# A change to a kernel

A Trainium2 kernel in raw Bass. Each change is traced through the code before it is run; then its result is given, and at the end why.

## The inputs

From the reference program:

~~~python
kernel_name = 'mk_cond_resid_d4_seqx_r4_e90b1c'
~~~

The reference program's inputs, by name, type and shape:

~~~text
x: float32 [128, 64, 1024]
itok_B_8_3872: int32 [128]
itok_B_0_15: int32 [128]
itok_B_6_15: int32 [128]
itok_B_0_2: int32 [128]
L0_cond_log_dt: float32 [64]
L0_cond_C: float32 [64, 64, 2]
L0_cond_log_A_real: float32 [64, 64]
L0_cond_A_imag: float32 [64, 64]
L0_cond_D: float32 [64]
L1_cond_weights: float32 [16, 64, 64]
L2_cond_base_weight: float32 [1024, 1024]
L2_cond_base_bias: float32 [1024]
L2_cond_lora_A_w: float32 [32, 16, 1024]
L2_cond_lora_B_w: float32 [32, 1024, 16]
L3_cond_W: float32 [1024, 1024]
L3_cond_lora_A: float32 [5, 1024, 32]
L3_cond_lora_B_w: float32 [1024, 32]
~~~

## The kernel

This version passes the check below. Parts that the changes do not touch are left out, as marked.

~~~python
import math
import concourse.bass as bass
from concourse import mybir
F32, F32R = mybir.dt.float32, mybir.dt.float32r
I32, U8 = mybir.dt.int32, mybir.dt.uint8
ALU = mybir.AluOpType
ACT = mybir.ActivationFunctionType
B, C, T = 128, 64, 1024
N = 64
P = 128
K8 = T // P
S1 = 16
A2N, R2 = 32, 16
L3N, R3 = 5, 32
AR, LR = A2N * R2, L3N * R3
G = 32
HB = T // 2
TILES = B // 2
KR = 2 * R2 + 2 * R3
# ... lines 20 to 22 left out
TWO_PI = 6.283184
LOG2E = 1.4426950408889634
LN2_HI, LN2_LO = 0.693145751953125, 1.4286068203094172e-06
QT = T // 4
# ... lines 27 to 38 left out
def program(nc, x, steps, cond, adapter, labeler, log_dt, ssm_c, log_a_real, a_imag, ssm_d,
            mix_w, w2, bias2, lora2_a, lora2_b, w3, lora3_a, lora3_b, out):
    base = (nc.sbuf_base + 63) // 64 * 64
    def at(name, shape, dtype, offset):
        size = math.prod(shape[1:]) * mybir.dt.size(dtype)
        assert base + offset + size <= LAYOUT_END, (name, base + offset + size)
        return nc.alloc_sbuf_tensor_at(name, shape, dtype, offset=base + offset), (offset + size + 31) // 32 * 32
    def f(ap):
        return ap.bitcast(F32)
# ... lines 48 to 61 left out
            raws.append(at(f"raw{start}_{i}", [P, HB], F32, o_w[i] + 4 * start)[0])
    ident, o = at("ident", [P, P], F32, o_fixed)
# ... lines 64 to 69 stand in the diff
    staged, o = [], o_st
    for i in range(2):
        t, o = at(f"staged{i}", [P, 2, K8, P], F32R, o)
# ... lines 73 to 79 stand in the diff
    phase, o = at("phase", [P, 6], F32, o)
# ... lines 81 to 87 stand in the diff
        t, o = at(name, [parts, cols], dtype, o)
        return t
    logs, exps = nat("logs", N + 1), nat("exps", N + 1)
    e_k, e_f, e_q, e_2k = (nat(f"e_{n}", N + 1) for n in "kfqs")
    e_i = nat("e_i", N + 1, I32)
# ... lines 93 to 113 stand in the diff
        p2[i], o = at(f"p2_{i}", [P, K8, P], F32, o)
    b2raw, o_b2 = at("b2raw", [P, K8, 3 * P], F32, o)
    b2_out, o = at("b2_out", [P, 2, T], F32R, o_b2)
# ... lines 117 to 123 stand in the diff
    fac_w, o_fac_t = at("fac_w", [P, C, G], F32, o_fac_w)
# ... lines 125 to 132 stand in the diff
        p2_late.append(t)
    assert o <= o_fac_t
    toep_raw, xt, ut, dt, toep, utf, tri = [], [], [], [], [], [], []
    o = o_rest
# ... lines 137 to 143 stand in the diff
                ("ut", ut, [P, 2, K8, P], F32R), ("dt", dt, [P, 2, 2, P], F32R), ("utf", utf, [P, 3, P], F32),
# ... lines 145 to 182 left out
    kern_d = nc.dram_tensor("kern_d", [C, T + P], F32).ap()
    x1_d = nc.dram_tensor("x1_d", [B, C, T], F32).ap()
    b2_d = nc.dram_tensor("b2_d", [A2N, R2, 2, T], F32).ap()
# ... lines 186 to 197 stand in the diff
    STAGED = [("d0", p2[0]), ("d4", p2[4])] + [(f"b2_{m}", b2raw[:, :, m * P:(m + 1) * P]) for m in range(3)] + [
        ("d1", p2[1]), ("d5", p2[5]), ("d2", p2[2]), ("d6", p2[6]), ("d3", p2_late[0]), ("d7", p2_late[1]), ("b2_3", b2raw3)]
    def target(name):
        return ps[ORDER[J[name]][1]]
    def done(name):
# ... lines 203 to 213 stand in the diff
    consts = sem("consts")
    chain = sem("chain")
    pchain = sem("pchain")
    base_ready = sem("base_ready")
    trig_in, trig_out = sem("trig_in"), sem("trig_out")
    part_ready = sem("part_ready")
    fac_sum, fac_mid = sem("fac_sum"), sem("fac_mid")
    fac_turns, fac_decay = sem("fac_turns"), sem("fac_decay")
# ... lines 222 to 236 stand in the diff
            eng.wait_ge(semaphore, value)
# ... lines 238 to 251 left out
    with nc.Block() as block:
        @block.sync
        def _(sp):
# ... lines 255 to 285 stand in the diff
            sp.wait_ge(job_free, freed("c"))
            sp.dma_start(c_d[0:AR].rearrange("(m p) n -> p m n", p=P), c_out[:]).then_inc(c_stored, 16)
            sp.dma_start(c_d[AR:AR + 1], c_row[:]).then_inc(c_stored, 16)
            sp.wait_ge(split_const, 4)
            sp.dma_start(row_d.unsqueeze(0), f(b2_out[0:1])).then_inc(const_stored, 16)
            sp.dma_start(b3_d, f(b2_out[B3_ROWS])).then_inc(const_stored, 16)
            sp.wait_ge(kern_ready, 1)
            sp.dma_start(kern_d[:, 0:T].rearrange("h (q r) -> q h r", q=G), kern[:]).then_inc(kern_stored, 16)
# ... lines 294 to 301 stand in the diff
                sp.dma_start(xt[u][:], x[:, bass.ds(4 * k + u, 1), :].squeeze(1)).then_inc(x_in[u], 16)
# ... lines 303 to 338 left out
                sp.wait_ge(x1_stored[u], 16 * GROUPS)
# ... lines 340 to 346 stand in the diff
            made = [0]
            def const(ins):
                made[0] += 1
                ins.then_inc(consts, 1)
                pool.wait_ge(consts, made[0])
# ... lines 352 to 372 stand in the diff
                ins.then_inc(pchain, 1)
                pool.wait_ge(pchain, steps_done[0])
            tt = nc.gpsimd.tensor_tensor
# ... lines 376 to 416 stand in the diff
                stage_low(n)
# ... lines 418 to 445 left out
            for half in range(2):
                rows = slice(C * half, C * half + C)
                link(tt(mix[rows], mix[rows], ident[rows, C * half:C * half + C].unsqueeze(1).to_broadcast([C, S1, C]), ALU.add))
        @block.scalar
        def _(act):
            copy = nc.scalar.activation
            def trig(to, scale, bias):
# ... lines 453 to 469 stand in the diff
                    act.wait_ge(job_done, done(STAGED[n - 2][0]))
                copy(staged[n % 2][:, 0], of[:], ACT.Copy).then_inc(staged_hi, 1)
            def lower_high(i):
                act.wait_ge(job_done, done(f"d{i}"))
                copy(quadrant(i, 0, M1), target(f"d{i}")[:, 0:HB], ACT.Copy).then_inc(d_hi, 1)
            def upper_high(i):
                t = target(f"d{i + 4}")
                act.wait_ge(job_done, done(f"d{i + 4}"))
                copy(quadrant(i, 0, M2), t[:, 0:HB], ACT.Copy).then_inc(d_hi, 1)
                act.wait_ge(d_raw, 4 * i + 3)
                copy(plain(i, 0, M3), t[:, HB:T], ACT.Copy).then_inc(d_hi, 1)
                copy(quadrant(i, 0, M5), raw_m5[i][:], ACT.Copy).then_inc(d_hi, 1)
                copy(plain(i, 0, M6), raw_m6[i][:], ACT.Copy).then_inc(d_hi, 1)
                copy(plain(i, 0, M7), raw_m7[i][:], ACT.Copy).then_inc(d_hi, 1)
                act.wait_ge(d_raw, 4 * i + 4)
                copy(quadrant(i, 0, M4), raw_m4[i][:], ACT.Copy).then_inc(d_hi, 1)
# ... lines 486 to 528 stand in the diff
            stage_high(8)
# ... lines 530 to 536 stand in the diff
            stage_high(10)
            act.wait_ge(staged_lo, 11)
            act.wait_ge(kern_stored, 32)
# ... lines 540 to 565 left out
        def _(dve):
            count = [0]
            def link(ins):
                count[0] += 1
                ins.then_inc(chain, 1)
# ... lines 571 to 578 stand in the diff
                link(ts(k, k, 127.0, None, ALU.min))
                link(stt(r, k, -LN2_HI, z, ALU.mult, ALU.add))
# ... lines 581 to 584 left out
                link(ts(ki, k, 127.0, None, ALU.add))
# ... lines 586 to 591 stand in the diff
            link(ts(decay[:], ar, step_time, -1.0, ALU.mult, ALU.mult))
            link(ts(angle[:], aim[:], step_time, None, ALU.mult))
            link(ts(turns[:], angle[:], 1.0 / (2 * math.pi), None, ALU.mult))
# ... lines 595 to 618 stand in the diff
            link(nc.vector.reciprocal(den[:], den[:]))
# ... lines 620 to 641 left out
            link(tt(both(3), twice(tmp), twice(tmp2), ALU.add))
# ... lines 643 to 662 stand in the diff
            def lower_low(i):
                t = target(f"d{i}")
                dve.wait_ge(job_done, done(f"d{i}"))
                nc.vector.tensor_copy(raw_m7[i][:], t[:, HB:T]).then_inc(d_raw, 1)
                dve.wait_ge(d_hi, 7 * i + 1)
                tt(quadrant(i, 1, M1), t[:, 0:HB], f(quadrant(i, 0, M1)), ALU.subtract)
                dve.wait_ge(d_raw, 4 * i + 1)
                tt(raw_m5[i][:], raw_m7[i][:], t[:, 0:HB], ALU.subtract).then_inc(job_free, 1)
            def upper_low(i):
                t = target(f"d{i + 4}")
                dve.wait_ge(job_done, done(f"d{i + 4}"))
                dve.wait_ge(job_free, freed(f"d{i}"))
                tt(raw_m6[i][:], t[:, HB:T], raw_m5[i][:], ALU.subtract).then_inc(d_raw, 1)
                tt(raw_m7[i][:], t[:, HB:T], raw_m7[i][:], ALU.subtract).then_inc(d_raw, 1)
                dve.wait_ge(d_raw, 4 * i + 3)
                dve.wait_ge(d_hi, 7 * i + 2)
                tt(raw_m4[i][:], t[:, 0:HB], raw_m6[i][:], ALU.subtract).then_inc(d_raw, 1)
                tt(quadrant(i, 1, M2), t[:, 0:HB], f(quadrant(i, 0, M2)), ALU.subtract)
                dve.wait_ge(d_hi, 7 * i + 3)
                tt(plain(i, 1, M3), t[:, HB:T], f(plain(i, 0, M3)), ALU.subtract).then_inc(job_free, 1)
# ... lines 683 to 691 left out
            def b2_low(m, to):
# ... lines 693 to 702 stand in the diff
            dve.wait_ge(job_done, done("a3a"))
            for h in range(2):
                nc.vector.tensor_copy(lora3_out[:, :, 3 * h:3 * h + 3, :].rearrange("p l c r -> p c l r"),
                                      target("a3a")[:, h * HB:h * HB + 3 * LR].rearrange("p (c l r) -> p c l r", c=3, l=L3N)
                                      ).then_inc(chain if h == 0 else job_free, 1)
            count[0] += 1
# ... lines 709 to 714 stand in the diff
            dve.wait_ge(fac_mid, 1)
# ... lines 716 to 719 left out
            dve.wait_ge(fac_turns, 2)
# ... lines 721 to 727 left out
            dve.wait_ge(job_done, done("c"))
            link(nc.vector.tensor_copy(c_out[:, 0:3], t[:, 0:3 * LR].rearrange("p (m n) -> p m n", m=3)))
            link(nc.vector.tensor_copy(c_out[:, 3], t[:, HB:HB + LR]))
# ... lines 731 to 745 stand in the diff
                                      target(f"k{i}")[0:G, :].rearrange("q (h r) -> q h r", r=G)).then_inc(job_free, 1)
# ... lines 747 to 765 stand in the diff
            dve.wait_ge(staged_lo, 11)
            dve.wait_ge(kern_stored, 32)
# ... lines 768 to 770 left out
            def transposed_low(k, u):
# ... lines 772 to 778 left out
                tt(udiff[:], ps[0][:, 0:QT].rearrange("p (i b) -> p i b", i=2), utf[u % 2][:, 0:2], ALU.subtract).then_inc(diff_ready, 1)
                dve.wait_ge(dt_hi, h + 1)
                tt(dt[u % 2][:, 1], udiff[:], f(dt[u % 2][:, 0]), ALU.subtract).then_inc(dt_lo, 1)
            def masked(k, u):
                h = 4 * k + u
                y, shared = ps[2 + u % 2], ps[1][:, (u % 2) * HB:(u % 2) * HB + QT]
# ... lines 785 to 791 stand in the diff
                tt(y[:, HB + QT:T], y[:, HB + QT:T], shared_in[:], ALU.subtract).then_inc(unfold_done, 1)
                dve.wait_ge(unfold_done, h + 1)
                dve.sem_inc(mask_begun, 1)
                nc.vector.copy_predicated(xt[u][:, HB:T], mask[:, HB:T], y[:, HB:T]).then_inc(x1_ready, 1)
# ... lines 796 to 809 left out
        def _(pe):
            mm = nc.tensor.matmul
            PASSES = ((0, 0), (0, 1), (1, 0))
            def job(name):
                j, to = J[name], ORDER[J[name]][1]
                users = [n for n, t in ORDER[:j] if t == to]
                if users and users[-1] == "par":
                    pe.wait_ge(part_ready, 1)
                elif users:
                    pe.wait_ge(job_free, freed(users[-1]))
                return ps[to]
# ... lines 821 to 825 left out
            def split_job(name, between=None):
                n = stages.index(name)
                t = job(name)
                pe.wait_ge(staged_lo, n + 1)
                for half in range(2):
                    cols = slice(half * HB, (half + 1) * HB)
                    for c in range(K8):
                        for a, b in PASSES:
                            ins = mm(t[:, cols], staged[n % 2][:, a, c, :], p3[:, c, b, cols],
                                     start=c == a == b == 0, stop=c == K8 - 1 and a == 1)
                    if half == 0 and between is not None:
                        between()
                ins.then_inc(job_done, 1)
            def chunk_of(t, n, c):
                for half in range(2):
                    cols = slice(half * HB, (half + 1) * HB)
                    for a, b in PASSES:
# ... lines 843 to 873 stand in the diff
                    n = i - first
# ... lines 875 to 884 stand in the diff
                            lambda c: a3raw[:, c, :])
# ... lines 886 to 899 stand in the diff
                for h in range(C // 2):
# ... lines 901 to 915 stand in the diff
                pe.wait_ge(x_in[u], 16 * k + 16)
# ... lines 917 to 921 left out
            def convolve(k, u):
# ... lines 923 to 941 left out
                for i in range(half_t):
                    to = HB if i >= 2 else HB + QT
# ... lines 944 to 994 left out
        sem(n) for n in ("h_part", "hrow_ready", "turned", "hc_ready", "adapted", "hs_hi", "hs_lo"))
# ... lines 996 to 1006 left out
    def h_table(half, m):
        start = (half * 4 + m) * WIDE + H_AT[m]
        cols = weights[:, :, start:start + KR]
# ... lines 1010 to 1025 left out
    with nc.Block() as block:
        @block.sync
        def _(sp):
            def load_x1(n, v):
                sp.dma_start(x1_in[v][:], x1_rows[bass.ds(2 * n + v, 1)].squeeze(0)).then_inc(x1_landed[v], 16)
            def load_c(v, a, l):
                for b in range(2):
                    rows = slice(b * (R2 + R3), b * (R2 + R3) + R2)
                    cols = bass.ds(l[b] * R3, R3)
                    sp.dma_start(c_gath[v][rows, H3], c_adapters[bass.ds(a[b], 1), :, cols].squeeze(0)).then_inc(c_landed[v], 16)
                    sp.dma_start(c_gath[v][KS + b:KS + b + 1, H3], c_d[AR:AR + 1, cols]).then_inc(c_landed[v], 16)
            def load_stack(v, a):
                for b in range(2):
                    row = b * (R2 + R3)
# ... lines 1040 to 1263 left out
        def _(pe):
            mm = nc.tensor.matmul
            PASSES = ((0, 0), (0, 1), (1, 0))
            QUARTERS = ((0, 0), (1, 0), (1, 1), (0, 1))
            def quarter(n, q):
                v, half = QUARTERS[q]
# ... lines 1270 to 1277 left out
            def turn(n, v):
# ... lines 1279 to 1285 left out
            def product(operand, m, shared, own, chunks, is_wide):
                for i in chunks:
                    for a, b in PASSES:
                        first, end = i == a == b == 0, i == K4 - 1 and a == 1
# ... lines 1290 to 1361 left out
            over_pairs(pe, pair)
# ... lines 1363 to 1376 stand in the diff
    program(nc, *args)
    r = run_bass_kernel_spmd(nc, [arrays], core_ids=[0])
    return r.results[0]["out_0"]
~~~

## The check

Each version is built for the chip and then run in the instruction-level simulator with its race detector on. The run must end, and the outputs must be finite and agree with the reference within bounds. A version can fail by a data race, a semaphore race, a deadlock, NaN or inf, wrong values, a read of memory that it has not written, or a refusal by the build. The simulator fills memory that was never written with NaN and refuses most reads of bytes that still belong to an earlier tile.

## Change 1, to the kernel above

~~~diff
--- before.py
+++ after.py
@@ -64,6 +64,7 @@
     index, o = at("index", [1, 3 * B], I32, o)
     mix, o_mask = at("mix", [P, S1, C], F32, o)
     b3t, _ = at("b3t", [P, T], F32, o)
+    waste = b3t
     mask, o_x = at("mask", [P, T], U8, o_mask)
     B3_ROWS = slice(2 * R2, KS)
     p3, o_st = at("p3", [P, K8, 2, T], F32R, o_x)
@@ -73,7 +74,6 @@
         staged.append(t)
     o_rest = o
     a3raw, o = at("a3raw", [P, K8, LR], F32, o)
-    b3_raw, o = at("b3_raw", [P, K8, R3], F32, o)
     b2raw3, o = at("b2raw3", [P, K8, P], F32, o)
     part, o = at("part", [P, 4, C], F32, o)
     grid, o = at("grid", [P, 2, G], F32, o)
@@ -81,7 +81,7 @@
     last, o = at("last", [G, 1], F32, o)
     dcol, o = at("dcol", [G, C], F32, o)
     bias_col, o = at("bias_col", [P, K8], F32, o)
-    bias_p3, o = at("bias_p3", [P, K8], F32, o)
+    ones, o = at("ones", [P, 1], F32, o)
     o = o_w[0]
     def nat(name, cols, dtype=F32, parts=C):
         nonlocal o
@@ -93,21 +93,20 @@
     aim, cri = nat("aim", N), nat("cri", 2 * N)
     decay, angle, em1, turns, frac, sin1, sinh, cosm1, zr, zi, den, nr, ni, tmp, tmp2 = (
         nat(f"n_{n}", N) for n in range(15))
-    par = nat("par", 4 * 2 * N)
     lens_i, lens = nat("lens_i", 1, I32, P), nat("lens", 1, parts=P)
-    bias8 = nat("bias8", P, parts=K8)
     zero = nat("zero", P)
     ramp = nat("ramp", T, parts=P)
-    waste = nat("waste", T, parts=P)
     assert o <= o_w[1]
     p2, o = [None] * K8, o_w[1]
     for i in (1, 5):
         p2[i], o = at(f"p2_{i}", [P, K8, P], F32, o)
-    lora_a_raw, o_c = at("lora_a_raw", [P, AR // P, T], F32, o)
+    o_c = o
     for i in (0, 4, 3, 7):
         p2[i], o = at(f"p2_{i}", [P, K8, P], F32, o)
+    b3_in, o = at("b3_in", [P, T], F32, o)
     c_out, o = at("c_out", [P, AR // P, LR], F32, o_c)
     c_row, o = at("c_row", [1, LR], F32, o)
+    par, o = at("par", [C, 4 * 2 * N], F32, o_c + 4 * (4 * K8 * P + T))
     assert o <= o_w[2]
     o = o_w[2]
     for i in (2, 6):
@@ -117,7 +116,7 @@
     lora3_out, _ = at("lora3_out", [P, L3N, K8, R3], F32, o_b2)
     o_late = o_w[4 - 1] + 4 * BLOCK - 4 * K8 * T
     assert o <= o_late
-    w3_raw, o = at("w3_raw", [P, K8, T], F32, o_late)
+    p3_raw, o = at("p3_raw", [P, K8, T], F32, o_late)
     assert o == o_fixed
     fac_u, o_fac_v = at("fac_u", [P, C, G], F32, o_late)
     fac_v, o_fac_w = at("fac_v", [P, C, G], F32, o_fac_v)
@@ -125,8 +124,6 @@
     fac_t, o = at("fac_t", [P, C, G], F32, o_fac_t)
     kern, _ = at("kern", [G, C, G], F32, o_fac_t)
     assert o <= o_fixed
-    lora2_out, o = at("lora2_out", [P, A2N, K8, R2], F32, o_late)
-    assert o <= o_fac_w
     p2_late, o = [], o_fac_w
     for i in (3, 7):
         t, o = at(f"p2_late{i}", [P, K8, P], F32, o)
@@ -137,7 +134,7 @@
     for name, to, shape, dtype in (("toep_raw0", toep_raw, [P, TOEP + TFOLD], F32), ("xt0", xt, [P, T], F32)):
         t, o = at(name, shape, dtype, o)
         to.append(t)
-    assert o <= o_rest + 4 * (K8 * LR + K8 * R3 + K8 * P)
+    assert o <= o_rest + 4 * (K8 * LR + K8 * P) + 4 * 4 * C
     o = o_x
     for i in range(2):
         for name, to, shape, dtype in (
@@ -186,12 +183,12 @@
     c_d = nc.dram_tensor("c_d", [AR + 1, LR], F32).ap()
     b3_d = nc.dram_tensor("b3_d", [R3, 2, T], F32).ap()
     row_d = nc.dram_tensor("row_d", [2, T], F32).ap()
-    a2_d = nc.dram_tensor("a2_d", [A2N, P, K8 * R2], F32).ap()
+    a2_d = lora2_a
     a3_d = nc.dram_tensor("a3_d", [L3N, P, K8 * R3], F32).ap()
-    ORDER = [(f"t{i}", 1 + i % 3) for i in range(K8)] + [
-        ("d0", 0), ("par", 1), ("d4", 3), ("a3a", 2), ("a3b", 1), ("b2_0", 0), ("b2_1", 3), ("b2_2", 2),
-        ("c", 1), ("row", 0), ("b3", 3), ("k0", 2), ("k1", 1), ("la0", 0), ("la1", 3), ("la2", 2), ("la3", 1),
-        ("d1", 0), ("d5", 3), ("d2", 2), ("d6", 0), ("d3", 1), ("d7", 2), ("b2_3", 3)]
+    ORDER = [
+        ("d0", 0), ("d4", 3), ("a3a", 2), ("a3b", 1), ("par", 0), ("b2_0", 3), ("b2_1", 2), ("b2_2", 1),
+        ("c", 0), ("row", 3), ("d1", 2), ("d5", 1), ("k0", 0), ("k1", 3),
+        ("d2", 2), ("d6", 0), ("d3", 1), ("d7", 2), ("b2_3", 3)]
     J = {name: j for j, (name, _) in enumerate(ORDER)}
     JOBS = len(ORDER)
     BLOCKS = (0, 4, 1, 5, 2, 6, 3, 7)
@@ -203,11 +200,11 @@
         return J[name] + 1
     def freed(name):
         return J[name] + 1 if J[name] < J["par"] else J[name]
-    SMALL, LATER = 3, 8
-    CONSTS = 7 + 12 + 1
+    SMALL, LATER = 3, 7
+    CONSTS = 7 + 1 + 12 + 1
     sem = nc.alloc_semaphore
-    in_small, in_later, in_la, in_b2, in_b2_3, in_a3, in_b3, in_mix = (
-        sem(f"in_{n}") for n in ("small", "later", "la", "b2", "b2_3", "a3", "b3", "mix"))
+    in_small, in_later, in_b2, in_b2_3, in_a3, in_b3, in_mix = (
+        sem(f"in_{n}") for n in ("small", "later", "b2", "b2_3", "a3", "b3", "mix"))
     in_w3 = [sem(f"in_w3_{i}") for i in range(K8)]
     in_w2 = [sem(f"in_w2_{i}") for i in range(K8)]
     in_late = [sem(f"in_late{i}") for i in range(2)]
@@ -222,15 +219,17 @@
     fac_arg, fac_sin, fac_exp = sem("fac_arg"), sem("fac_sin"), sem("fac_exp")
     factors = sem("factors")
     w3_ready, p2_ready = sem("w3_ready"), sem("p2_ready")
-    job_done, job_hi = sem("job_done"), sem("job_hi")
+    job_done = sem("job_done")
+    p3_hi, p3_lo = sem("p3_hi"), sem("p3_lo")
     job_free = sem("job_free")
     d_hi, d_raw = sem("d_hi"), sem("d_raw")
     staged_hi, staged_lo = sem("staged_hi"), sem("staged_lo")
     kern_ready, kern_stored = sem("kern_ready"), sem("kern_stored")
+    nat_done, biased = sem("nat_done"), sem("biased")
     split_const, const_stored = sem("split_const"), sem("const_stored")
     bias_ready = sem("bias_ready")
     b2_hi, b2_stored = sem("b2_hi"), sem("b2_stored")
-    c_stored, a2_stored, a3_stored = sem("c_stored"), sem("a2_stored"), sem("a3_stored")
+    c_stored, a3_stored = sem("c_stored"), sem("a3_stored")
     p3_part = sem("p3_part")
     def ready(eng, semaphore, value):
         if not isinstance(value, int) or value > 0:
@@ -255,31 +254,22 @@
             for to, of in ((logs[:, 0:N], log_a_real), (logs[:, N:N + 1], log_dt.unsqueeze(1)), (aim[:], a_imag)):
                 sp.dma_start(to, of).then_inc(in_small, 16)
             def load_p2(to, i, landed):
-                cols = slice(i * P, (i + 1) * P)
-                sp.dma_start(to[:], w2.rearrange("(c p) t -> p c t", p=P)[:, :, cols]).then_inc(landed, 16)
-            for i in range(K8):
-                cols = slice(i * P, (i + 1) * P)
-                sp.dma_start(w3_raw[:, :, cols], w3.rearrange("(c p) d -> p c d", p=P)[:, :, cols]).then_inc(in_w3[i], 16)
-                if i == 1:
-                    load_p2(p2[0], 0, in_w2[0])
-                    sp.wait_ge(consts, 7)
-                    sp.dma_start(kern_d[:, T:T + P], zero[:]).then_inc(kern_stored, 16)
-            for i in BLOCKS[1:]:
+                sp.dma_start(to[:], w2[i].rearrange("p (c t) -> p c t", c=K8)).then_inc(landed, 16)
+            load_p2(p2[0], 0, in_w2[0])
+            for c in range(K8):
+                sp.dma_start(p3_raw[:, c], w3[:, c * T:(c + 1) * T]).then_inc(in_w3[c], 16)
+            load_p2(p2[4], 4, in_w2[4])
+            sp.dma_start(a3raw[:], lora3_a.rearrange("p (c n) -> p c n", c=K8)).then_inc(in_a3, 16)
+            for i in BLOCKS[2:]:
                 load_p2(p2[i], i, in_w2[i])
-            for c in range(K8):
-                sp.dma_start(a3raw[:, c, :].rearrange("p (l r) -> p l r", r=R3),
-                             lora3_a.rearrange("l (c p) r -> c p l r", p=P)[c]).then_inc(in_a3, 16)
-            b2_in = lora2_b.rearrange("a (c p) r -> c p a r", p=P)
-            split = 3 * P // R2
-            for c in range(K8):
-                sp.dma_start(b2raw[:, c, :].rearrange("p (a r) -> p a r", r=R2), b2_in[c, :, 0:split]).then_inc(in_b2, 16)
-            for c in range(K8):
-                sp.dma_start(b2raw3[:, c, :].rearrange("p (a r) -> p a r", r=R2), b2_in[c, :, split:A2N]).then_inc(in_b2_3, 16)
-            sp.dma_start(b3_raw[:], lora3_b.rearrange("(c p) r -> p c r", p=P)).then_inc(in_b3, 16)
+            split = K8 * 3 * P
+            sp.dma_start(b2raw[:], lora2_b[:, 0:split].rearrange("p (c n) -> p c n", c=K8)).then_inc(in_b2, 16)
+            sp.dma_start(b2raw3[:], lora2_b[:, split:].rearrange("p (c n) -> p c n", c=K8)).then_inc(in_b2_3, 16)
+            sp.dma_start(b3_in[B3_ROWS], lora3_b).then_inc(in_b3, 16)
+            sp.wait_ge(consts, CONSTS)
+            sp.dma_start(kern_d[:, T:T + P], zero[:]).then_inc(kern_stored, 16)
             sp.wait_ge(job_free, freed("a3b"))
             sp.dma_start(a3_d.rearrange("l p n -> p l n"), lora3_out[:].rearrange("p l c r -> p l (c r)")).then_inc(a3_stored, 16)
-            sp.wait_ge(job_done, done("a3b"))
-            sp.dma_start(lora_a_raw[:], lora2_a.rearrange("(c a) r t -> (a r) c t", c=AR // P)).then_inc(in_la, 16)
             for m in range(3):
                 sp.wait_ge(job_free, freed(f"b2_{m}"))
                 sp.dma_start(b2_rows[m * P:(m + 1) * P], f(b2_out[:])).then_inc(b2_stored, 16)
@@ -294,8 +284,6 @@
             sp.wait_ge(job_done, done("k1"))
             for v in range(2):
                 load_p2(p2_late[v], (3, 7)[v], in_late[v])
-            sp.wait_ge(job_free, freed("la3"))
-            sp.dma_start(a2_d.rearrange("a p n -> p a n"), lora2_out[:].rearrange("p a c r -> p a (c r)")).then_inc(a2_stored, 16)
             def load_x(k, u):
                 if not isinstance(k, int) or k > 0:
                     sp.wait_ge(x1_stored[u], 16 * k)
@@ -340,7 +328,6 @@
             sp.wait_ge(b2_stored, 16 * (AR // P))
             sp.wait_ge(c_stored, 32)
             sp.wait_ge(const_stored, 32)
-            sp.wait_ge(a2_stored, 16)
             sp.wait_ge(a3_stored, 16)
         @block.gpsimd
         def _(pool):
@@ -352,21 +339,23 @@
             const(nc.gpsimd.memset(ident[:], 0.0))
             const(nc.gpsimd.affine_select(ident[:], ident[:], pattern=[[-1, P]], base=0, channel_multiplier=1,
                                           compare_op=ALU.not_equal, fill=1.0))
-            const(nc.gpsimd.iota(grid[:, 0, :], pattern=[[-G, G]], base=G * (G - 1), channel_multiplier=0,
-                                 allow_small_or_imprecise_dtypes=True))
-            const(nc.gpsimd.iota(grid[:, 1, :], pattern=[[-1, G]], base=G - 1, channel_multiplier=0,
-                                 allow_small_or_imprecise_dtypes=True))
-            const(nc.gpsimd.memset(last[:], 0.0))
-            const(nc.gpsimd.affine_select(last[:], last[:], pattern=[[0, 1]], base=1 - G, channel_multiplier=1,
-                                          compare_op=ALU.not_equal, fill=1.0))
-            const(nc.gpsimd.memset(zero[:], 0.0))
-            for half, turns3 in enumerate(((0.25, 0.5, 0.25), (0.5, 0.75, 0.0))):
-                for j, turn in enumerate(turns3):
-                    const(nc.gpsimd.memset(phase[64 * half:64 * half + 64, j:j + 1], turn))
-                    const(nc.gpsimd.memset(phase[64 * half:64 * half + 64, 3 + j:4 + j], turn * TWO_PI))
-            const(nc.gpsimd.iota(ramp[:], pattern=[[1, T]], base=0, channel_multiplier=0,
-                                 allow_small_or_imprecise_dtypes=True))
-            assert made[0] == CONSTS
+            def later_consts():
+                const(nc.gpsimd.iota(grid[:, 0, :], pattern=[[-G, G]], base=G * (G - 1), channel_multiplier=0,
+                                     allow_small_or_imprecise_dtypes=True))
+                const(nc.gpsimd.iota(grid[:, 1, :], pattern=[[-1, G]], base=G - 1, channel_multiplier=0,
+                                     allow_small_or_imprecise_dtypes=True))
+                const(nc.gpsimd.memset(last[:], 0.0))
+                const(nc.gpsimd.affine_select(last[:], last[:], pattern=[[0, 1]], base=1 - G, channel_multiplier=1,
+                                              compare_op=ALU.not_equal, fill=1.0))
+                const(nc.gpsimd.memset(zero[:], 0.0))
+                const(nc.gpsimd.memset(ones[:], 1.0))
+                for half, turns3 in enumerate(((0.25, 0.5, 0.25), (0.5, 0.75, 0.0))):
+                    for j, turn in enumerate(turns3):
+                        const(nc.gpsimd.memset(phase[64 * half:64 * half + 64, j:j + 1], turn))
+                        const(nc.gpsimd.memset(phase[64 * half:64 * half + 64, 3 + j:4 + j], turn * TWO_PI))
+                const(nc.gpsimd.iota(ramp[:], pattern=[[1, T]], base=0, channel_multiplier=0,
+                                     allow_small_or_imprecise_dtypes=True))
+                assert made[0] == CONSTS
             steps_done = [0]
             def link(ins):
                 steps_done[0] += 1
@@ -376,41 +365,49 @@
             def stage_low(n):
                 pool.wait_ge(staged_hi, n + 1)
                 tt(staged[n % 2][:, 1], STAGED[n][1][:], f(staged[n % 2][:, 0]), ALU.subtract).then_inc(staged_lo, 1)
-            def w3_identity(i):
+            def p3_identity(i):
                 pool.wait_ge(in_w3[i], 16)
-                block_of = w3_raw[:, i, i * P:(i + 1) * P]
+                block_of = p3_raw[:, i, i * P:(i + 1) * P]
                 tt(block_of, block_of, ident[:], ALU.add).then_inc(w3_ready, 1)
             def p2_identity(to, i, landed):
                 pool.wait_ge(landed, 16)
                 tt(to[:, i, :], to[:, i, :], ident[:], ALU.add).then_inc(p2_ready, 1)
-            for i in range(K8):
-                w3_identity(i)
-                if i == 1:
-                    p2_identity(p2[0], 0, in_w2[0])
-                if i == 2:
-                    stage_low(0)
-            for i in BLOCKS[1:]:
+            p2_identity(p2[0], 0, in_w2[0])
+            p3_identity(0)
+            stage_low(0)
+            for i in range(1, K8):
+                p3_identity(i)
+            p2_identity(p2[4], 4, in_w2[4])
+            later_consts()
+            stage_low(1)
+            for i in BLOCKS[2:]:
                 p2_identity(p2[i], i, in_w2[i])
-                if i == 1:
-                    stage_low(1)
             def across(j):
                 return part[:, j, :].unsqueeze(2).to_broadcast([P, C, G])
             def steps_of(j):
                 return grid[:, j, :].unsqueeze(1).to_broadcast([P, C, G])
+            pool.wait_ge(biased, 2)
+            link(tt(waste[:], p3_raw[:, 0, :], p3_raw[:, 1, :], ALU.add))
+            for c in range(2, K8):
+                pool.wait_ge(biased, c + 1)
+                ins = tt(waste[:], waste[:], p3_raw[:, c, :], ALU.add)
+                if c < K8 - 1:
+                    link(ins)
+            ins.then_inc(bias_ready, 1)
+            stage_low(2)
+            stage_low(3)
             pool.wait_ge(part_ready, 1)
+            pool.wait_ge(p3_lo, K8)
             pool.wait_ge(bias_ready, 1)
-            pool.wait_ge(job_done, done("t7"))
             tt(fac_v[:], across(1), steps_of(0), ALU.mult).then_inc(fac_turns, 1)
             tt(fac_t[:], across(0), steps_of(0), ALU.mult).then_inc(fac_decay, 1)
-            stage_low(2)
             pool.wait_ge(fac_exp, 1)
             pool.wait_ge(fac_sin, 1)
             link(tt(fac_u[:], fac_u[:], fac_t[:], ALU.mult))
+            stage_low(4)
             tt(fac_u[:], fac_u[:], across(2), ALU.mult).then_inc(fac_sum, 1)
-            stage_low(3)
             pool.wait_ge(fac_arg, 2)
             tt(fac_v[:], across(1), steps_of(1), ALU.mult).then_inc(fac_turns, 1)
-            stage_low(4)
             pool.wait_ge(fac_mid, 1)
             tt(fac_t[:], across(0), steps_of(1), ALU.mult).then_inc(fac_decay, 1)
             for n in range(5, len(STAGED)):
@@ -453,17 +450,16 @@
                 nc.scalar.activation(to, to, ACT.Sin, scale=scale, bias=bias).then_inc(fac_sin, 1)
             for to, of in ((cri[:], ssm_c.rearrange("h n c -> h (n c)")), (lens_i[:], steps.unsqueeze(1)),
                            (dcol[:], ssm_d.unsqueeze(0).to_broadcast([G, C])),
-                           (bias8[:], bias2.rearrange("(c p) -> c p", p=P)),
+                           (bias_col[:], bias2),
                            (index[:, 0:B], cond.unsqueeze(0)), (index[:, B:2 * B], adapter.unsqueeze(0)),
-                           (index[:, 2 * B:3 * B], labeler.unsqueeze(0)),
-                           (b3t[:], bias2.unsqueeze(0).to_broadcast([P, T]))):
+                           (index[:, 2 * B:3 * B], labeler.unsqueeze(0))):
                 act.dma_start(to, of).then_inc(in_later, 16)
             def stage_high(n):
                 name, of = STAGED[n]
                 if name == "b2_3":
-                    act.wait_ge(in_b2_3, 16 * K8)
+                    act.wait_ge(in_b2_3, 16)
                 elif name[0] == "b":
-                    act.wait_ge(in_b2, 16 * K8)
+                    act.wait_ge(in_b2, 16)
                 else:
                     act.wait_ge(p2_ready, (1, 2, 0, 0, 0, 3, 4, 5, 6, 9, 10)[n])
                 if n >= 2:
@@ -486,43 +482,46 @@
             def b2_high(m, to):
                 act.wait_ge(job_done, done(f"b2_{m}"))
                 copy(to[:, 0], target(f"b2_{m}"), ACT.Copy).then_inc(b2_hi, 1)
+            stage_high(0)
             for i in range(K8):
-                act.wait_ge(job_done, done(f"t{i}"))
-                copy(p3[:, i, 0, :], target(f"t{i}"), ACT.Copy).then_inc(job_hi, 1)
-                if i == 0:
-                    act.wait_ge(trig_in, 1)
-                    nc.scalar.activation(sin1[:], frac[:], ACT.Sin, scale=TWO_PI).then_inc(trig_out, 1)
-                    nc.scalar.activation(sinh[:], frac[:], ACT.Sin, scale=TWO_PI / 2).then_inc(trig_out, 1)
-                if i == 1:
-                    stage_high(0)
+                act.wait_ge(w3_ready, i + 1)
+                copy(p3[:, i, 0, :], p3_raw[:, i, :], ACT.Copy).then_inc(p3_hi, 1)
             stage_high(1)
+            act.wait_ge(trig_in, 1)
+            nc.scalar.activation(sin1[:], frac[:], ACT.Sin, scale=TWO_PI).then_inc(trig_out, 1)
+            nc.scalar.activation(sinh[:], frac[:], ACT.Sin, scale=TWO_PI / 2).then_inc(trig_out, 1)
+            act.wait_ge(in_later, 16 * LATER)
+            for i in range(K8):
+                act.wait_ge(p3_lo, i + 1)
+                nc.scalar.activation(p3_raw[:, i, :], p3_raw[:, i, :], ACT.Identity, scale=bias_col[:, i:i + 1]).then_inc(biased, 1)
             act.wait_ge(kern_stored, 16)
-            act.wait_ge(part_ready, 1)
-            act.wait_ge(bias_ready, 1)
+            act.wait_ge(nat_done, 1)
             lower_high(0)
+            upper_high(0)
+            stage_high(2)
+            stage_high(3)
             act.wait_ge(fac_decay, 1)
             nc.scalar.activation(fac_t[:], fac_t[:], ACT.Exp).then_inc(fac_exp, 1)
             act.wait_ge(fac_arg, 1)
             trig(fac_u[:], -TWO_PI, phase[:, 3:4])
-            stage_high(2)
             act.wait_ge(fac_arg, 2)
             trig(fac_w[:], -TWO_PI, phase[:, 4:5])
-            upper_high(0)
-            stage_high(3)
             act.wait_ge(a3_stored, 16)
             b2_high(0, b2_out)
             stage_high(4)
+            act.wait_ge(b2_stored, 16)
+            b2_high(1, b2_out)
+            stage_high(5)
             act.wait_ge(fac_decay, 2)
             nc.scalar.activation(fac_t[:], fac_t[:], ACT.Exp).then_inc(fac_exp, 1)
             act.wait_ge(fac_arg, 3)
             trig(fac_w[:], -TWO_PI, phase[:, 5:6])
-            for m in (1, 2):
-                act.wait_ge(job_done, done(f"b2_{m}"))
-                act.wait_ge(b2_stored, 16 * m)
-                b2_high(m, b2_out)
-                stage_high(m + 4)
+            act.wait_ge(b2_stored, 32)
+            b2_high(2, b2_out)
+            stage_high(6)
             act.wait_ge(staged_lo, 7)
             act.wait_ge(c_stored, 32)
+            act.wait_ge(split_const, 4)
             lower_high(1)
             stage_high(7)
             upper_high(1)
@@ -530,7 +529,6 @@
             act.wait_ge(staged_lo, 9)
             act.wait_ge(b2_stored, 48)
             act.wait_ge(const_stored, 32)
-            act.wait_ge(a2_stored, 16)
             lower_high(2)
             stage_high(9)
             upper_high(2)
@@ -571,8 +569,8 @@
                 dve.wait_ge(chain, count[0])
             tt, ts, stt = nc.vector.tensor_tensor, nc.vector.tensor_scalar, nc.vector.scalar_tensor_tensor
             def p3_low(i):
-                dve.wait_ge(job_hi, i + 1)
-                tt(p3[:, i, 1, :], target(f"t{i}"), f(p3[:, i, 0, :]), ALU.subtract).then_inc(job_free, 1)
+                dve.wait_ge(p3_hi, i + 1)
+                tt(p3[:, i, 1, :], p3_raw[:, i, :], f(p3[:, i, 0, :]), ALU.subtract).then_inc(p3_lo, 1)
             def exp_parts(z, k, r, q, two_k, ki):
                 link(ts(k, z, LOG2E, ROUND, ALU.mult, ALU.add))
                 link(ts(k, k, ROUND, -126.0, ALU.subtract, ALU.max))
@@ -586,6 +584,8 @@
                 link(ts(two_k.bitcast(I32), ki, 23, None, ALU.logical_shift_left))
             dve.wait_ge(in_small, 16 * SMALL)
             exp_parts(logs[:], e_k[:], e_f[:], e_q[:], e_2k[:], e_i[:])
+            for i in range(K8):
+                p3_low(i)
             link(tt(e_q[:], e_q[:], e_2k[:], ALU.mult))
             link(tt(exps[:], e_q[:], e_2k[:], ALU.add))
             ar, step_time = exps[:, 0:N], exps[:, N:N + 1]
@@ -595,24 +595,16 @@
             link(ts(tmp[:], turns[:], ROUND, ROUND, ALU.add, ALU.subtract))
             dve.wait_ge(chain, count[0])
             tt(frac[:], turns[:], tmp[:], ALU.subtract).then_inc(trig_in, 1)
-            p3_low(0)
-            p3_low(1)
             exp_parts(decay[:], e_k[:, 0:N], e_f[:, 0:N], e_q[:, 0:N], e_2k[:, 0:N], e_i[:, 0:N])
             link(tt(e_q[:, 0:N], e_q[:, 0:N], e_2k[:, 0:N], ALU.mult))
             link(ts(e_f[:, 0:N], e_2k[:, 0:N], 1.0, None, ALU.subtract))
             link(tt(em1[:], e_q[:, 0:N], e_f[:, 0:N], ALU.add))
-            p3_low(2)
-            p3_low(3)
-            p3_low(4)
             dve.wait_ge(trig_out, 2)
             link(tt(tmp[:], sinh[:], sinh[:], ALU.mult))
             link(ts(cosm1[:], tmp[:], -2.0, None, ALU.mult))
             link(stt(zr[:], cosm1[:], 1.0, em1[:], ALU.add, ALU.mult))
             link(tt(zr[:], zr[:], cosm1[:], ALU.add))
             link(stt(zi[:], em1[:], 1.0, sin1[:], ALU.add, ALU.mult))
-            p3_low(5)
-            p3_low(6)
-            p3_low(7)
             link(tt(tmp[:], ar, ar, ALU.mult))
             link(tt(den[:], aim[:], aim[:], ALU.mult))
             link(tt(den[:], den[:], tmp[:], ALU.add))
@@ -643,20 +635,7 @@
             nc.vector.tensor_copy(lens[:], lens_i[:]).then_inc(base_ready, 1)
             dve.wait_ge(base_ready, 1)
             dve.wait_ge(consts, CONSTS)
-            link(ts(mask[:], ramp[:], lens[:], None, ALU.is_lt))
-            mask_made = count[0]
-            def bias_products(first, end):
-                for c in range(first, end):
-                    link(nc.vector.tensor_tensor_reduce(out=waste[:], in0=w3_raw[:, c, :], in1=b3t[:], scale=1.0, scalar=0.0,
-                                                        op0=ALU.mult, op1=ALU.add, accum_out=bias_p3[:, c:c + 1]))
-            dve.wait_ge(w3_ready, K8)
-            bias_products(0, 2)
-            dve.wait_ge(job_done, done("par"))
-            t = target("par")
-            link(nc.vector.tensor_copy(part[:], t[:, 0:4 * C].rearrange("p (j h) -> p j h", j=4)))
-            nc.vector.tensor_copy(bias_col[:], t[:, 4 * C:4 * C + K8]).then_inc(part_ready, 1)
-            bias_products(2, K8)
-            nc.vector.memset(waste[:, 0:1], 0.0).then_inc(bias_ready, 1)
+            ts(mask[:], ramp[:], lens[:], None, ALU.is_lt).then_inc(nat_done, 1)
             def reduced(to, of, j):
                 link(ts(to, of, phase[:, j:j + 1], ROUND, ALU.add, ALU.add))
                 stt(to, to, ROUND, of, ALU.subtract, ALU.subtract).then_inc(fac_arg, 1)
@@ -693,10 +672,8 @@
                 dve.wait_ge(b2_hi, m + 1)
                 tt(to[:, 1], target(f"b2_{m}"), f(to[:, 0]), ALU.subtract).then_inc(job_free, 1)
             dve.wait_ge(kern_stored, 16)
+            dve.wait_ge(nat_done, 1)
             lower_low(0)
-            dve.wait_ge(fac_turns, 1)
-            reduced(fac_u[:], fac_v[:], 0)
-            reduced(fac_w[:], fac_v[:], 1)
             upper_low(0)
             def across(j):
                 return part[:, j, :].unsqueeze(2).to_broadcast([P, C, G])
@@ -709,6 +686,12 @@
             dve.wait_ge(job_done, done("a3b"))
             nc.vector.tensor_copy(lora3_out[:, :, 6:8, :].rearrange("p l c r -> p c l r"),
                                   target("a3b")[:, 0:2 * LR].rearrange("p (c l r) -> p c l r", c=2, l=L3N)).then_inc(job_free, 1)
+            dve.wait_ge(job_done, done("par"))
+            nc.vector.tensor_copy(part[:], target("par")[:, 0:4 * C].rearrange("p (j h) -> p j h", j=4)).then_inc(part_ready, 1)
+            dve.wait_ge(part_ready, 1)
+            dve.wait_ge(fac_turns, 1)
+            reduced(fac_u[:], fac_v[:], 0)
+            reduced(fac_w[:], fac_v[:], 1)
             dve.wait_ge(fac_exp, 1)
             dve.wait_ge(fac_sin, 2)
             tt(fac_w[:], fac_w[:], fac_t[:], ALU.mult).then_inc(fac_mid, 1)
@@ -731,15 +714,19 @@
             nc.vector.tensor_copy(c_row[:], t[0:1, HB + LR:HB + 2 * LR]).then_inc(job_free, 1)
             dve.wait_ge(job_done, done("row"))
             nc.vector.tensor_copy(b3t[0:1], target("row")[0:1, :]).then_inc(job_free, 1)
-            dve.wait_ge(job_done, done("b3"))
-            ts(b3t[B3_ROWS], target("b3")[0:R3, :], 0.5, None, ALU.mult).then_inc(job_free, 1)
-            dve.wait_ge(job_free, freed("b3"))
+            dve.wait_ge(in_b3, 16)
+            link(ts(b3_in[B3_ROWS], b3_in[B3_ROWS], 0.5, None, ALU.mult))
+            dve.wait_ge(job_free, freed("row"))
             dve.wait_ge(b2_stored, 48)
-            for rows in (slice(0, 1), B3_ROWS):
-                nc.vector.tensor_copy(b2_out[rows, 0], b3t[rows]).then_inc(split_const, 1)
+            for rows, of in ((slice(0, 1), b3t), (B3_ROWS, b3_in)):
+                nc.vector.tensor_copy(b2_out[rows, 0], of[rows]).then_inc(split_const, 1)
             dve.wait_ge(split_const, 2)
-            for rows in (slice(0, 1), B3_ROWS):
-                tt(b2_out[rows, 1], b3t[rows], f(b2_out[rows, 0]), ALU.subtract).then_inc(split_const, 1)
+            for rows, of in ((slice(0, 1), b3t), (B3_ROWS, b3_in)):
+                tt(b2_out[rows, 1], of[rows], f(b2_out[rows, 0]), ALU.subtract).then_inc(split_const, 1)
+            dve.wait_ge(staged_lo, 7)
+            dve.wait_ge(c_stored, 32)
+            lower_low(1)
+            upper_low(1)
             for i in range(2):
                 dve.wait_ge(job_done, done(f"k{i}"))
                 nc.vector.tensor_copy(kern[:, i * C // 2:(i + 1) * C // 2, :],
@@ -747,19 +734,10 @@
             dve.wait_ge(job_free, freed("k1"))
             link(ts(dcol[:], dcol[:], 1.0, last[:], ALU.add, ALU.mult))
             tt(kern[:, :, G - 1], kern[:, :, G - 1], dcol[:], ALU.add).then_inc(kern_ready, 1)
-            for i in range(4):
-                dve.wait_ge(job_done, done(f"la{i}"))
-                nc.vector.tensor_copy(lora2_out[:, :, 2 * i:2 * i + 2, :].rearrange("p a c r -> p c a r"),
-                                      target(f"la{i}").rearrange("p (c a r) -> p c a r", c=2, a=A2N)).then_inc(job_free, 1)
-            dve.wait_ge(staged_lo, 7)
-            dve.wait_ge(c_stored, 32)
-            lower_low(1)
-            upper_low(1)
             sums_low(0)
             sums_low(1)
             dve.wait_ge(staged_lo, 9)
             dve.wait_ge(const_stored, 32)
-            dve.wait_ge(a2_stored, 16)
             lower_low(2)
             upper_low(2)
             sums_low(2)
@@ -785,7 +763,7 @@
                 dve.wait_ge(conv_done, h + 1)
                 ready(dve, unfold_done, h)
                 nc.vector.tensor_copy(shared_in[:], shared).then_inc(shared_out, 1)
-                dve.wait_ge(chain, mask_made)
+                dve.wait_ge(nat_done, 1)
                 nc.vector.copy_predicated(xt[u][:, 0:HB], mask[:, 0:HB], y[:, 0:HB])
                 dve.wait_ge(shared_out, h + 1)
                 tt(y[:, HB:HB + QT], y[:, HB:HB + QT], shared_in[:], ALU.add)
@@ -843,31 +821,20 @@
                         ins = mm(t[:, cols], staged[n % 2][:, a, c, :], p3[:, c, b, cols],
                                  start=c == a == b == 0, stop=c == K8 - 1 and a == 1)
                 return ins
-            def transpose_w3(i):
-                t = job(f"t{i}")
-                pe.wait_ge(w3_ready, i + 1)
-                for c in range(K8):
-                    ins = nc.tensor.transpose(t[:, c * P:(c + 1) * P], w3_raw[:, c, i * P:(i + 1) * P], ident[:])
-                ins.then_inc(job_done, 1)
-            for i in range(3):
-                transpose_w3(i)
             for c in range(K8):
-                if c + 3 < K8:
-                    transpose_w3(c + 3)
-                pe.wait_ge(job_free, freed(f"t{c}"))
+                pe.wait_ge(p3_lo, c + 1)
                 pe.wait_ge(staged_lo, 1)
-                ins = chunk_of(target("d0"), 0, c)
+                ins = chunk_of(job("d0"), 0, c)
             ins.then_inc(job_done, 1)
             def parameters():
                 t = job("par")
                 pe.wait_ge(base_ready, 1)
-                pe.wait_ge(in_later, 16 * LATER)
                 for q in range(4):
-                    nc.tensor.transpose(t[:, q * C:(q + 1) * C], par[:, q * 2 * N:(q + 1) * 2 * N], ident[0:C, 0:C])
-                nc.tensor.transpose(t[:, 4 * C:4 * C + K8], bias8[:], ident[0:K8, 0:K8]).then_inc(job_done, 1)
-            split_job("d4", between=parameters)
+                    ins = nc.tensor.transpose(t[:, q * C:(q + 1) * C], par[:, q * 2 * N:(q + 1) * 2 * N], ident[0:C, 0:C])
+                ins.then_inc(job_done, 1)
+            split_job("d4")
             pe.wait_ge(p2_ready, K8)
-            pe.wait_ge(in_a3, 16 * K8)
+            pe.wait_ge(in_a3, 16)
             for name, first, end in (("a3a", 0, 6), ("a3b", 6, 8)):
                 t = job(name)
                 for i in range(first, end):
@@ -875,10 +842,12 @@
                     start = n // 3 * HB + n % 3 * LR
                     ins = over_chunks(t[:, start:start + LR], lambda c: p2[i][:, c, :], lambda c: a3raw[:, c, :])
                 ins.then_inc(job_done, 1)
+            parameters()
             for m in range(3):
                 split_job(f"b2_{m}")
             t = job("c")
-            pe.wait_ge(in_b2_3, 16 * K8)
+            pe.wait_ge(in_later, 16 * LATER)
+            pe.wait_ge(in_b2_3, 16)
             for m in range(4):
                 start = m // 3 * HB + m % 3 * LR
                 over_chunks(t[:, start:start + LR], lambda c: b2raw3[:, c, :] if m == 3 else b2raw[:, c, m * P:(m + 1) * P],
@@ -886,14 +855,12 @@
             over_chunks(t[0:1, HB + LR:HB + 2 * LR], lambda c: bias_col[:, c:c + 1], lambda c: a3raw[:, c, :]).then_inc(job_done, 1)
             t = job("row")
             pe.wait_ge(bias_ready, 1)
-            for c in range(K8):
-                ins = mm(t[0:1, c * P:(c + 1) * P], bias_p3[:, c:c + 1], ident[:], start=True, stop=True)
+            for half in range(2):
+                cols = slice(half * HB, (half + 1) * HB)
+                ins = mm(t[0:1, cols], ones[:], waste[:, cols], start=True, stop=True)
             ins.then_inc(job_done, 1)
-            t = job("b3")
-            pe.wait_ge(in_b3, 16)
-            for c in range(K8):
-                ins = nc.tensor.transpose(t[0:R3, c * P:(c + 1) * P], b3_raw[:, c, :], ident[:])
-            ins.then_inc(job_done, 1)
+            for name in ("d1", "d5"):
+                split_job(name)
             pe.wait_ge(factors, 1)
             for q in range(2):
                 t = job(f"k{q}")
@@ -901,15 +868,7 @@
                     c = q * C // 2 + h
                     ins = mm(t[0:G, h * G:(h + 1) * G], fac_u[:, c, :], fac_v[:, c, :], start=True, stop=True)
                 ins.then_inc(job_done, 1)
-            pe.wait_ge(in_la, 16)
-            for q in range(4):
-                t = job(f"la{q}")
-                for i in range(2 * q, 2 * q + 2):
-                    for c in range(AR // P):
-                        to = i % 2 * HB + c * P
-                        ins = nc.tensor.transpose(t[:, to:to + P], lora_a_raw[:, c, i * P:(i + 1) * P], ident[:])
-                ins.then_inc(job_done, 1)
-            for name in ("d1", "d5", "d2", "d6", "d3", "d7"):
+            for name in ("d2", "d6", "d3", "d7"):
                 split_job(name)
             def transpose_x(k, u):
                 h = 4 * k + u
@@ -1363,14 +1322,26 @@
 _INS = ["x", "itok_B_8_3872", "itok_B_0_15", "itok_B_6_15", "itok_B_0_2", "L0_cond_log_dt", "L0_cond_C",
         "L0_cond_log_A_real", "L0_cond_A_imag", "L0_cond_D", "L1_cond_weights", "L2_cond_base_weight",
         "L2_cond_base_bias", "L2_cond_lora_A_w", "L2_cond_lora_B_w", "L3_cond_W", "L3_cond_lora_A", "L3_cond_lora_B_w"]
+def _packed(np, a, split):
+    return np.concatenate([a[:, :, :split].reshape(len(a), -1), a[:, :, split:].reshape(len(a), -1)], axis=1)
 def kernel(**inputs):
     import numpy as np
     from concourse import bacc
     from concourse.bass_utils import run_bass_kernel_spmd
     nc = bacc.Bacc("TRN2", target_bir_lowering=False, num_devices=1, dynamic_dma_scratch_size=1024)
+    layouts = {
+        "L2_cond_base_weight": lambda w: w.reshape(8, 128, 8, 128).transpose(2, 1, 0, 3).reshape(8, 128, 1024),
+        "L2_cond_base_bias": lambda b: b.reshape(8, 128).T,
+        "L2_cond_lora_A_w": lambda a: a.reshape(32, 16, 8, 128).transpose(0, 3, 2, 1).reshape(32, 128, 128),
+        "L2_cond_lora_B_w": lambda b: _packed(np, b.reshape(32, 8, 128, 16).transpose(2, 1, 0, 3).reshape(128, 8, 512), 384),
+        "L3_cond_W": lambda w: w.reshape(1024, 8, 128).transpose(2, 1, 0).reshape(128, 8192),
+        "L3_cond_lora_A": lambda a: a.reshape(5, 8, 128, 32).transpose(2, 1, 0, 3).reshape(128, 1280),
+        "L3_cond_lora_B_w": lambda b: b.T,
+    }
     arrays, args = {}, []
     for name in _INS:
-        a = np.ascontiguousarray(inputs[name])
+        a = np.asarray(inputs[name])
+        a = np.ascontiguousarray(layouts[name](a) if name in layouts else a)
         arrays[f"in_{name}"] = a
         args.append(nc.dram_tensor(f"in_{name}", a.shape, mybir.dt.from_np(a.dtype), kind="ExternalInput").ap())
     args.append(nc.dram_tensor("out_0", (B, C, T), F32, kind="ExternalOutput").ap())
~~~

### Trace

1. Hunks in order.
- `waste` becomes `b3t`. `b3_raw`, `bias8`, `lora_a_raw` and `lora2_out` go. `ones` replaces `bias_p3`. `b3_in` and `par` move into the `o_w[1]` region; `w3_raw` becomes `p3_raw`.
- The toep/xt0 bound is rewritten and `a2_d` becomes an input. `ORDER` loses t*, b3 and la*, and moves par, d1 and d5.
- LATER is 7 and CONSTS gains 1. New semaphores are `p3_hi`, `p3_lo`, `nat_done` and `biased`.
- SP loads packed layouts. Pool gets `later_consts` and the bias sum. ACT and DVE are reordered, PE drops its weight transposes, and the host packs the arrays.

2. Space. From `o_w[1]`: p2_1 and p2_5 take 8192, giving `o_c`. Four p2 take 16384 and `b3_in` 4096. `par` starts at `o_c + 4*(4096+1024)` = +20480, exactly the end of `b3_in`, and is 2048 long. The end is 8192+20480+2048 = 30720. Is 4·BLOCK at least that? BLOCK is not printed. The passing assert `o <= o_late` holds 8192+12288+8192 = 28672 past `o_w[2]` below `o_w[3]+4·BLOCK-32768`. With evenly spaced regions this gives 8·BLOCK ≥ 61440, so 4·BLOCK ≥ 30720, and `par` fits. The rest bound was 1280+256+1024 floats and is now 1280+1024+256, unchanged at 10240 bytes.

3. Host layouts. W3 becomes `[p, c, d] = W[d, 128c+p]`, which is what the removed transposes put into `p3[:, c]`. The identity lands at column 128i+p of chunk i, right. W2: `transpose(2,1,0,3)` gives [i,p,c,t], the old slice. lora2_a gives [a,p,(c r)], the old `a2_d`. lora2_b is [p,c,512] cut at 384, and 8·384 = 3072 equals `split`. lora3_a gives [p,c,(l r)]; lora3_b.T is [32,1024] for partitions 32 to 63. Bias is [128,8] for `bias_col`. All shapes match.

4. Counts. The ACT list has cri, lens_i, dcol, bias_col and three index parts: 7 = LATER. Constants are ident 2, grid 2, last 2, zero 1, ones 1, phase 12, ramp 1: 21 = CONSTS.

5. p3 path. Pool waits `in_w3[i]`, adds ident and increments `w3_ready`. ACT waits i+1, copies and increments `p3_hi`. DVE waits i+1, subtracts and increments `p3_lo`. PE waits c+1. At i=0, 3 and 7 the values are 1, 4 and 8. ACT's in-place scaling waits `p3_lo` i+1, so the DVE read of that chunk is over, and `in_later` 112 has landed `bias_col`. A per-partition scale is legal (the Trainium skill, "ScalarE: Activation LUTs").

6. Bias row. Pool waits `biased` 2 and adds chunks 0 and 1 under `link`. c=2 waits 3, and c=7 waits 8 with c=6 already linked, so no accumulated read is early. PE computes ones.T @ waste in two 512-column halves, one bank each. This is the sum over p,c of (W + identity)[t,128c+p]·bias, the former row. `ones` is written before `bias_ready` on Pool, with consts waits. `waste` shares bytes with `mix`, as `b3t` did; `b3t[0:1]` is written after `job_done` of row, when the PE read is over. The mix load is in a left-out line.

7. Banks and `job_free`. Indices: d0 0, d4 1, a3a 2, a3b 3, par 4, b2_0..2 5-7, c 8, row 9, d1 10, d5 11, k0 12, k1 13, d2 14, d6 15, d3 16, d7 17, b2_3 18. The printed DVE releases run d0, d4, a3a, a3b, then row as 9, d1 10, d5 11, k0 12, k1 13, agreeing with `freed`. PE issues in the same order. par on `ps[0]` waits `freed("d0")` = 1, after ACT's read too because the DVE op waits `d_hi` 1. c waits `part_ready`; k0 waits 8, k1 9, d2 10, d6 12, d3 11, d7 14, b2_3 13. The final holder of each tensor is unchanged.

8. Is `o_w[0]` reused too early? ACT and DVE wait `kern_stored` 16 and `nat_done` 1 before d0's results. `nat_done` follows every natural-space operation, including the mask's read of ramp; `zero` has been read by its DMA. `par` lies elsewhere, so PE may read it late, behind `base_ready`. Nothing live remains there.

9. Is `o_w[1]` reused too early? ACT waits `staged_lo` 7, `c_stored` 32 and `split_const` 4 before `lower_high(1)`. The first covers d1 and d5 staging, the last the reads of `b3_in`. PE's reads of p2 and par precede c. DVE's own splits come earlier on its in-order queue and are also behind `d_hi` 8 for the main writes. Covered.

10. fac buffers over `p3_raw`. Pool waits `part_ready`, `p3_lo` 8 and its own sum before `fac_v` and `fac_t`. DVE writes `fac_u` only after `fac_turns` 1. Every p3_raw reader is finished. `phase` reaches ACT through `kern_stored`, since SP waits CONSTS.

11. Deadlock, first half. ACT: stage 0, p3 copies, stage 1 (`p2_ready` 2), trig, scaling. Pool reaches p2_4 without needing ACT beyond stage 0, then makes the constants. DVE waits `trig_out` and CONSTS, and both come. Stages 2 and 3 need d0 and d4 done. PE then runs a3a, a3b and par; DVE produces `part_ready`, Pool `fac_turns`, DVE `fac_arg` 2, ACT `fac_exp` and `fac_sin` 2.

12. Second half. ACT now waits `b2_stored` 16 and does `b2_high(1)` before the second Exp. That needs `b2_low(0)` on DVE before any wait for `fac_exp` 2. Its place is in left-out lines between `fac_mid` and c, so this cannot be closed in print. The four lines before `fac_turns` 2 leave room for it. `fac_sum` comes after `stage_low(4)`, whose stage_high needs only b2_0 done, so no printed cycle appears. Stage 5 needs b2_1 done, with `staged_lo` 4 available. Each b2 store follows a b2_high that waited for the previous store, so thresholds 16 and 32 are unambiguous.

13. Tail. d1 needs `staged_lo` 6 and d5 needs 7; stage 6 waits b2_2. DVE's split waits row and `b2_stored` 48, then d1 and d5, then k0 and k1. `kern_ready` lets SP load `p2_late` after k1, and Pool raises `p2_ready` to 9 and 10. Stage 9 waits d2. No cycle appears. `part` now lies under toep_raw0/xt0; its readers end before `factors`, and so before k1, after which SP goes on to the x loads.

14. Weighing. No printed line yields a fault. The riskiest new access is ACT overwriting `b3_in` in region 1, closed by `act.wait_ge(split_const, 4)`. The remaining risk is the hidden DVE position of `b2_low(0)`, with a deadlock if it is late. The forecast is a pass.

Verdict before the run: it passes the check (chance of passing: 82 in 100).

### Result

The version failed with a data race.

~~~text
RaceCondition: Single-core race (core 0)
WRITE(raw6912_1_57) without proper synchronization with prior op READ(b3_in_117) which is DVE instruction #109, but this WRITE is only synchronized with DVE instructions through #107.
Prior Instruction I-1144 : DVE TensorTensor out=[dt.float32r@b2_out_124_set+66560:[[2048, 32], [1, 1024]]] in=[dt.float32@b3_in_117_set+32768:[[1024, 32], [1, 1024]], dt.float32@b2_out_124_set+65536:[[2048, 32], [1, 1024]]] op=AluOpType.subtract  update:S[split_const]++1
Current Instruction I-1148 : DVE TensorCopy wait:S[job_done]>=11 out=[dt.float32@raw6912_1_57_set:[[512, 128], [1, 512]]] in=[dt.float32@ps_set+2560:[[4096, 128], [1, 512]]]  update:S[d_raw]++1
~~~

## Why change 1 failed

Another version passed the same check. Against the failing version:

~~~diff
--- before.py
+++ after.py
@@ -723,6 +723,7 @@
             dve.wait_ge(split_const, 2)
             for rows, of in ((slice(0, 1), b3t), (B3_ROWS, b3_in)):
                 tt(b2_out[rows, 1], of[rows], f(b2_out[rows, 0]), ALU.subtract).then_inc(split_const, 1)
+            dve.wait_ge(split_const, 4)
             dve.wait_ge(staged_lo, 7)
             dve.wait_ge(c_stored, 32)
             lower_low(1)
~~~

The reported pair is two DVE instructions. The last split of the constants, `tt(b2_out[rows, 1], of[rows], f(b2_out[rows, 0]), ALU.subtract)` with `of` = `b3_in`, reads partitions 32 to 63 (offset 32768 = 32·1024) and is #109. Next on DVE comes `lower_low(1)`, which change 1 moved here. Its `tensor_copy(raw_m7[i][:], t[:, HB:T])` waits `job_done` 11 (d1 has index 10) and writes `raw6912_1`.

`b3_in` begins 8192+16384 = 24576 bytes past `o_w[1]` and ends at 28672. By the line `raws.append(at(f"raw{start}_{i}", [P, HB], F32, o_w[i] + 4 * start)[0])`, `raw6912_1` begins 4·6912 = 27648 bytes past `o_w[1]`, so the two overlap in the last 1024 bytes of `b3_in`.

The waits are `staged_lo` 7, `c_stored` 32 and `job_done` 11. None covers the increment of `split_const` to 4, and DVE itself waits only for 2, which covers through #107. By the message, the checker demands a completion wait here, even though both instructions are on DVE. The repair's `dve.wait_ge(split_const, 4)` supplies a real order.

A chip is likely unharmed (not run). #109 last wrote SBUF from partition 32, quadrant 1, and the copy writes from partition 0. Under the Trainium skill's held-instruction model ("VectorE: DVE Perf Modes"), an output in a different start quadrant holds the copy until every earlier Vector instruction has finished. The page calls this a model without a vendor document.

On a chip. Only the checker objects to this; by the code and the pages no harm to the result on a chip follows (not run).

The trace in hindsight. Step 9 went wrong. It listed the right region and the right reads, and gave ACT its `act.wait_ge(split_const, 4)`. It then cleared DVE with "DVE's own splits come earlier on its in-order queue" and "Covered". That takes queue order for completion order.

The printed code showed the gap. DVE's last wait on that semaphore is `dve.wait_ge(split_const, 2)`, the subtractions raise it to 4, and the waits before `lower_low(1)` name other semaphores. The other fallback, "behind `d_hi` 8 for the main writes", does not help either: `lower_low` issues the `raw_m7` copy before its `dve.wait_ge(d_hi, 7 * i + 1)`.

Step 14 repeated the error by naming only ACT as overwriting the region and closing it with ACT's wait. Its sentence "No printed line yields a fault" was therefore false as well. Step 2's sum also rested on evenly spaced regions, which it assumed. The deadlock risk that steps 12 and 14 left open is not what the message reports; the version that passed differs only by the added wait.

To carry over. When a block is moved behind instructions whose input bytes it overwrites, look for a wait on their final semaphore value on each writing engine, the reader's own engine included, and before the block's first write rather than its later ones.
